# A change to a kernel

A Trainium2 kernel in raw Bass. Each change is traced through the code before it is run; then its result is given, and at the end why.

## The inputs

The reference program's inputs, by name, type and shape:

~~~text
x: float32 [625, 1024]
src: int32 [20625]
dst: int32 [20625]
edge_type_8: int32 [20625]
L0_gnn_weight: float32 [8, 1024, 1024]
L0_gnn_root: float32 [1024, 1024]
L0_gnn_bias: float32 [1024]
L0_gnn_w_gate: float32 [2048, 1024]
L0_gnn_b_gate: float32 [1024]
L0_ffn_weight_int8: int8 [1024, 1024]
L0_ffn_weight_scale: float32 [1024, 1]
L0_ffn_bias: float32 [1024]
L1_gnn_W: float32 [1024, 1024]
L1_gnn_b: float32 [1024]
L1_ffn_router_w: float32 [1024, 8]
L1_ffn_w1: float32 [8, 1024, 256]
L1_ffn_b1: float32 [8, 256]
L1_ffn_w2: float32 [8, 256, 1024]
L1_ffn_b2: float32 [8, 1024]
L1_ffn_sw1: float32 [1024, 256]
L1_ffn_sb1: float32 [256]
L1_ffn_sw2: float32 [256, 1024]
L1_ffn_sb2: float32 [1024]
~~~

## The kernel

This version passes the check below. Parts that the changes do not touch are left out, as marked.

~~~python
from contextlib import ExitStack
import numpy as np
import concourse.bass as bass
from concourse import mybir
F32 = mybir.dt.float32
F32R = mybir.dt.float32r
BF16 = mybir.dt.bfloat16
I32 = mybir.dt.int32
I8 = mybir.dt.int8
ALU = mybir.AluOpType
ACT = mybir.ActivationFunctionType
AX = mybir.AxisListType.X
N, D, R, E = 625, 1024, 8, 20625
P, C = 125, 5
NPAD = 626
HV = ((0, 314), (314, 312))
RI = R * N
TILES = 165
TG = 5
TK = E // TILES
NG = TILES // TG
DUMMY = C * 128 * RI
ACCN = 128 * 25008
EARLIER = 1024.0
CAP = 196
HC = CAP // 2
# ... lines 27 to 32 left out
RT = 10
SW = 2048
NHE = 6
NB = 8
WINDOWS = (0, 4)
HALF = (slice(0, 512), slice(512, D))
# ... lines 39 to 41 left out
    def up(self, *events):
        self.n += self.step
        for ev in events:
            self.value_of[ev] = (self.sem, self.n)
        return self.sem, self.step
# ... lines 47 to 49 left out
    def wait_ge(self, sem, value):
        if self.had.get(id(sem), 0) < value:
            self.had[id(sem)] = value
            self.e.wait_ge(sem, value)
# ... lines 54 to 62 left out
class Banks:
# ... lines 64 to 66 left out
        self.turn, self.held, self.freed, self.of = 0, {}, [()] * NB, {}
    def take(self, name, *freed):
        while self.turn % NB in self.held.values():
            self.turn += 1
        b = self.turn % NB
        self.turn += 1
        self.held[name] = self.of[name] = b
        old = self.freed[b]
        self.freed[b] = freed or old
        return b, old
    def drop(self, *names):
        for name in names:
            del self.held[name]
def gnn_ffn_kernel(nc, x, src, dst, typ, w_root, w_rel, w_gate, w_gnn, w_e1, w_e2, w_s1, w_s2, w_int8,
# ... lines 81 to 83 left out
    eod = nc.dram_tensor("eo_scratch", (NS7 + 128, D), F32, kind="Internal").ap()
    keyd = nc.dram_tensor("key_scratch", (TILES, 128), F32, kind="Internal").ap()
# ... lines 86 to 89 left out
    with ExitStack() as ctx:
# ... lines 91 to 103 left out
        xTh = sb("xTh", [128, 8, NPAD], F32R)
        xTl = sb("xTl", [128, 8, NPAD], F32R)
        sb("holex", [128, 2 * C * D - 16 * NPAD], F32)
        Uw = sb("U", [128, C, D], F32)
# ... lines 108 to 110 left out
        EOs = sb("EOs", [HC, 3, D], F32, phx)
# ... lines 112 to 115 left out
        BAw = sb("BA", [128, D], F32)
        BBw = sb("BB", [128, D], F32)
        U, XL, BA, BB = Uw[0:P], XLw[0:P], BAw[0:P], BBw[0:P]
        ident = sb("ident", [128, 128], F32)
        identb = sb("identb", [128, 128], BF16)
        onesf = sb("onesf", [128, 128], F32)
        ones2 = sb("ones2", [P, 2], F32R)
# ... lines 123 to 140 left out
        ps = ctx.enter_context(nc.psum_tensor("ps", [128, NB, 512], F32))
# ... lines 142 to 150 left out
        er = [sb(f"er{i}", [TK, TILES], I32, ph0) for i in range(3)]
        kr = sb("kr", [TK, TILES], F32, ph0)
        kc = sb("kc", [128, TILES], F32, ph0)
        krT = sb("krT", [128, 2, 128], F32, ph0)
# ... lines 155 to 161 left out
        Z = sb("Z", [128, ACCN // 2048], F32, ph0)
        sb("hole0", [128, 1960], F32, ph0)
        Hp = sb("Hp", [128, NHE, 2, 512], F32R, ph0)
# ... lines 165 to 214 left out
        def count(name, step=1):
            counts.append(Count(ctx.enter_context(nc.semaphore(name)), value_of, step))
            return counts[-1]
        def at(*event):
            return value_of[event] if known else value_of.get(event, (None, 0))
        product = count("products_done")
        a_hi, v_lo, p_lo = count("act_high_parts"), count("dve_low_parts"), count("pool_low_parts")
        a_row, v_row, p_row = count("act_done"), count("dve_done"), count("pool_done")
        a_out, v_out = count("act_evicted"), count("dve_evicted")
        f_pe, f_dve = count("many_products"), count("many_dve")
# ... lines 225 to 230 stand in the diff
        d_kr = [count(f"key_rows{i}", 16) for i in range(4)]
        d_acc = count("adj_added", 16)
        d_he = [count(f"h_out{i}", 16) for i in range(NHE)]
        d_adj = [count(f"adj_in{i}", 16) for i in range(2)]
        d_h = [count(f"h_in{i}", 16) for i in range(RT)]
        d_xl = count("x_again", 16)
        d_fa, d_fh, d_gr = (count(f"{n}", 16) for n in ("many_adj", "many_h", "rest_in"))
        d_sm, d_b2, d_w8 = count("router_in", 16), count("b2_in", 16), count("int8_in", 16)
        d_lane = count("lanes_padded", 16)
        d_sc = count("slots_filled", 16)
        d_xe = [count(f"slots_in{i}", 16) for i in range(4)]
        d_eo = [count(f"expert_out{i}", 16) for i in range(3)]
        d_g = [count(f"expert_back{i}", 16) for i in range(2 * C)]
        d_out = count("out_stored", 16)
        banks = Banks()
        groups, tiles, tile = [], [], {}
        def group(source, rows, *names):
            for t, name in enumerate(names):
                tile[name] = len(tiles)
                tiles.append((len(groups), t, rows))
            groups.append((source, rows, len(names)))
        for q in range(4):
            group(w_root[q], 128, *[("root", q // 2, q % 2 * 4 + t) for t in range(4)])
        for q in range(4 * R):
            group(w_rel[q], 128, *[("rel", q // 4, q % 4 // 2, q % 2 * 4 + t) for t in range(4)])
        for hf in range(2):
# ... lines 257 to 263 left out
        for hf in range(2):
# ... lines 265 to 277 left out
        unit_tile = lambda unit, hf, k: tile[("root", hf, k) if unit == 0 else ("rel", unit - 1, hf, k) if unit <= R else ("zx", hf, k)]
        G0, S1 = tile["gnn", 0, 0], tile["s1", 0]
        pool_lo = [*range(G0 + 2, G0 + 10)]
        def places(i):
            g, t, rows = tiles[i]
            return stage[0:rows, g % 2, t * 512:(t + 1) * 512], rh[0:rows, i % RT, :], rl[0:rows, i % RT, :]
        def high_parts(e, on, to, split):
            for i in range(split[0], min(to, len(tiles))):
                if tiles[i][0] is None:
                    continue
                s, h, _ = places(i)
                on.wait_ge(*at("loaded", tiles[i][0]))
# ... lines 290 to 307 left out
        x_stat = lambda k, c: (xTh[:, k, c * P:(c + 1) * P], xTl[:, k, c * P:(c + 1) * P])
# ... lines 309 to 312 left out
        adjacency = lambda r: accd[0:DUMMY, :].rearrange("(c p f) o -> p c (f o)", c=C, p=128)[:, :, r * N:(r + 1) * N]
        acr = [a[:].rearrange("p (c i) -> p c i", c=C) for a in acb]
        keep = [sm[:, 7, :], sm[:, 4, :]]
        whole, rest = whole_[:, 0:C, 0:N], rest_[:, 0:C, 0:N]
# ... lines 317 to 319 left out
        gathered = [Uw[:, i, :] for i in range(C)] + [G[:, i, :] for i in range(7, 10)] + [BAw[:], BBw[:]]
        own_order = [(0, 0), (1, 0), (0, 1), (1, 1), (2, 0), (2, 1), (3, 0), (3, 1), (4, 0), (4, 1)]
        xe_row = lambda n, j: (2 * (n % 2) + j, n * CAP + j * HC)
        own_tile = lambda j, hf: len(tiles) + 2 * j + hf
# ... lines 324 to 329 stand in the diff
                source, rows, n = groups[g]
                name = next(k for k, i in tile.items() if tiles[i][0] == g)
                if g >= 2:
                    for i in range(len(tiles)):
                        if tiles[i][0] == g - 2:
                            on.wait_ge(*at("hi", i))
                            on.wait_ge(*at("lo", i))
                if name[0] == "gate" and g <= tiles[tile["gate", 0, 4]][0]:
                    on.wait_ge(*at("zx copied", 1))
                if g in (tiles[tile["e1", 2, 0]][0], tiles[tile["e2", 0, 0, 0]][0]):
# ... lines 340 to 353 stand in the diff
            def adjacency_in(r):
                on.wait_ge(*at("added", TILES - 1))
# ... lines 356 to 360 left out
            def h_in(r, hf):
                for k in range(C):
                    i = tile["h", r, hf, k]
# ... lines 364 to 370 stand in the diff
                    e.dma_start(*zeros[g - 12]).then_inc(*d_slot.up(("slot zero",)))
            h_in(0, 0)
# ... lines 373 to 375 left out
            for r in range(1, R):
# ... lines 377 to 380 left out
                if r == 2:
                    on.wait_ge(*at("unit", R + 1, 1, C - 1))
# ... lines 383 to 397 left out
            load(first("gnn", 1, 0))
            load(first("gnn", 1, 4))
            on.wait_ge(*at("ffn scaled", C - 1, 1))
            e.dma_start(BAw[:], nbias.partition_broadcast(128)).then_inc(*d_ba.up(("nbias",)))
            for g in range(first("s1", 0), first("s1", 0) + 9):
                load(g)
# ... lines 404 to 418 stand in the diff
                    for rows in (slice(0, 112), slice(112, P)):
                        e.dma_start(out_v[rows, c, HALF[hf]], X[rows, c, HALF[hf]]).then_inc(*d_out.up(("out",)))
            on.wait_ge(*at("out"))
        def tensor(e, on):
            def turn(name, c, source, *ready):
                for q in range(2):
                    b, freed = banks.take((name, "turn", c, q), (name, "lo", c, q))
                    for ev in (*ready, *freed):
                        on.wait_ge(*at(*ev))
                    on.wait_ge(*at("ident"))
# ... lines 429 to 431 left out
                    ins.then_inc(*product.up((name, "turned", c, q)))
                    banks.drop((name, "turn", c, q))
            def three(b, i, stats, first, last):
                rows = tiles[i][2]
# ... lines 436 to 441 left out
            def by_tile(name, first, K, stat, freed, ready=(), also=None):
                took = [banks.take((*name, c), freed(c)) for c in range(C)]
                for k in range(K):
                    for c, (b, old) in enumerate(took):
                        on.wait_ge(*at("lo", first + k))
                        for ev in (*ready, *(old if k == 0 else ())):
                            on.wait_ge(*at(*ev))
                        ins = three(b, first + k, stat(k, c), k == 0, k == K - 1)
                        if k == K - 1:
                            ins.then_inc(*product.up((*name, c), *([("used", first + k)] if c == C - 1 else [])))
                        elif c == C - 1:
                            ins.then_inc(*product.up(("used", first + k)))
                    if also:
                        also(k)
                banks.drop(*[(*name, c) for c in range(C)])
            def by_chunk(name, first, K, stat, freed, ready, between, middle):
                took = [banks.take((*name, c), freed(c)) for c in range(C)]
                for c, (b, old) in enumerate(took):
                    for k in range(K):
                        on.wait_ge(*at("lo", first + k))
                        for ev in (*ready(c), *(old if k == 0 else ())):
                            on.wait_ge(*at(*ev))
                        ins = three(b, first + k, stat(k, c), k == 0, k == K - 1)
                        if k == K - 1:
                            ins.then_inc(*product.up((*name, c), *([("used", first + k)] if c == C - 1 else [])))
                        elif c == C - 1:
                            ins.then_inc(*product.up(("used", first + k)))
                        if k == K // 2:
                            middle(c)
                    between(c)
# ... lines 472 to 485 stand in the diff
                    freed = lambda c, unit=unit, hf=hf: ("u" if unit == 0 else "he", unit, c, hf) if unit else ("u", 0, c, hf)
                    first = unit_tile(unit, hf, 0)
                    if unit == 0 and hf == 0:
                        by_chunk(("unit", 0, 0), first, 8, x_stat, freed, lambda c: (("n1", "lo", c, 1),), nothing,
# ... lines 490 to 496 stand in the diff
                b, freed = banks.take(("counts", r), ("numbers", r))
                on.wait_ge(*at("sources summed", r))
                on.wait_ge(*at("ones2"))
                for ev in freed:
                    on.wait_ge(*at(*ev))
                for c in range(C):
                    ins = e.matmul(ps[0:P, b, 2 * c:2 * c + 2], Sr[:, r % 2, c * P:(c + 1) * P], ones2[:], start=True, stop=True)
                ins.then_inc(*product.up(("counts", r)))
                banks.drop(("counts", r))
            def most_turned(k):
                if k == 3:
# ... lines 508 to 511 left out
                    e.transpose(ps[0:1, b, 0:P], qs[:, 4:5], ident[0:P, 0:P]).then_inc(*product.up(("most turned",)))
# ... lines 513 to 531 left out
            by_chunk(("gate", 0), tile["gate", 0, 0], 8, u_stat, lambda c: ("z", 0, c), lambda c: (("un", "lo", c, 1),),
                     lambda c: u_turn(C - 1) if c == 0 else None, nothing)
            end_chunks(("gate", 0))
            by_chunk(("gate", 1), tile["gate", 1, 0], 8, u_stat, lambda c: ("z", 1, c), lambda c: (), nothing, nothing)
# ... lines 536 to 643 left out
            def expert_turn(n):
                for j in range(2):
                    q, _ = xe_row(n, j)
# ... lines 647 to 765 left out
        def many_products(e, on, freed):
            for ev in [*many_starts, *freed]:
                on.wait_ge(*at(*ev))
            for r in range(R):
# ... lines 770 to 781 left out
                for hf in range(2):
                    for way in (5, 6):
                        edges = acb[1][0:P, :] if way == 5 else Ar[:, 0, :, :].rearrange("p c i -> p (c i)").bitcast(F32)
# ... lines 785 to 812 left out
        def scalar(e, on):
            split = [0]
            highs = lambda to: high_parts(e, on, to, split)
            def root(name, c):
                on.wait_ge(*at(name, "mv", c))
                on.wait_ge(*at("eps"))
                e.activation(sm[:, 0, c:c + 1], mv[:, c, 1:2], ACT.Sqrt, bias=epst[:, 0:1]).then_inc(*a_row.up((name, "root", c)))
            def norm(name, c, *ready):
                on.wait_ge(*at(name, "shift", c))
                for ev in ready:
                    on.wait_ge(*at(*ev))
                e.activation(U[:, c, :], X[:, c, :], ACT.Identity, bias=sm[:, 2, c:c + 1], scale=sm[:, 3, c:c + 1]).then_inc(*a_row.up((name, "norm", c)))
            def turned(name, c, th, *over):
                for q in range(2):
                    b = banks.of[name, "turn", c, q]
                    on.wait_ge(*at(name, "turned", c, q))
                    for ev in over:
# ... lines 830 to 840 stand in the diff
                    on.wait_ge(*at("equal", g - 4))
                e.dma_start(KR[:, g % 4, :], keyflat[g * TG * 128:(g + 1) * TG * 128].partition_broadcast(128)).then_inc(*d_kr[g % 4].up(("kr", g)))
            def adjacency_copy(r):
# ... lines 844 to 848 left out
                    on.wait_ge(*at("zx copied", 0))
                if r >= 2:
# ... lines 851 to 886 stand in the diff
                    if unit and unit <= R:
                        for c in range(C):
                            on.wait_ge(*at("unit", unit, hf, c))
                            if s + c >= NHE:
                                on.wait_ge(*at("he slot", s + c - NHE))
                            on.wait_ge(*at("rows below"))
                            e.copy(Hp[0:P, (s + c) % NHE, 0, :], ps[0:P, banks.of["unit", unit, hf, c], :]).then_inc(*a_out.up(("he high", unit, c, hf)))
                        for c in range(C):
                            on.wait_ge(*at("he", unit, c, hf))
                            e.dma_start(h_part(unit - 1, hf, c), Hp[:, s % NHE, :, :].bitcast(F32).rearrange("p a n -> p (a n)")).then_inc(
# ... lines 897 to 899 left out
            for hf in range(2):
                for c in range(C):
                    on.wait_ge(*at("he", R + 1, c, hf))
                    on.wait_ge(*at("unit", R + 1, 1, C - 1))
                    e.copy(ZX[:, c, HALF[hf]], zx_place(c, hf)).then_inc(*a_row.up(("zx copied", hf)))
# ... lines 905 to 912 left out
            highs(tile["gate", 0, 5])
# ... lines 914 to 916 left out
            highs(tile["gate", 0, 0] + RT)
# ... lines 918 to 920 left out
            for c in range(C):
                on.wait_ge(*at("un", "turned", c, 1))
                e.activation(U[:, c, :], U[:, c, :], ACT.Tanh).then_inc(*a_row.up(("tanh", c)))
            for c in range(C):
                on.wait_ge(*at("spread", R - 1, 1, C - 1))
                on.wait_ge(*at("xn", c))
                e.activation(X[:, c, :], XL[:, c, :], ACT.Identity, bias=mv[:, c, 0:1], scale=keep[1][:, c:c + 1]).then_inc(*a_row.up(("x plus xn", c)))
            highs(tile["gate", 1, 0] + RT)
            on.wait_ge(*at("degree"))
            e.activation(deg[:, 1, :], deg[:, 0, :], ACT.Sqrt).then_inc(*a_row.up(("degree root",)))
            for c in range(C):
                root("n2", c)
# ... lines 933 to 935 left out
            for k in range(1, 8):
                on.wait_ge(*at("w8"))
                on.wait_ge(*at("gate", 1, C - 1))
                e.copy(Wb[:, k, :], w8(k)).then_inc(*a_row.up(("wb", k)))
            for c in (1, 3, 4):
# ... lines 941 to 947 stand in the diff
                    turned("n3", c - 2, xTh)
                on.wait_ge(*at("adj turned", c))
                for n, (i, j) in enumerate(swaps(c)):
                    e.copy(part_of(AT, j, i), ps[0:P, banks.of["adj turn", c, n // 4], n % 4 * P:n % 4 * P + P]).then_inc(*a_out.up(("at", c)))
                root("n3", c)
                if c < C - 1:
                    norm("n3", c)
            def g_high(c, hf):
                on.wait_ge(*at("g", c, hf))
                on.wait_ge(*at("inverse root"))
                on.wait_ge(*at("ffn", C - 1, 1))
                e.activation(gh[:, c, HALF[hf]], U[:, c, HALF[hf]], ACT.Copy, scale=deg[:, 3, c:c + 1]).then_inc(*a_row.up(("g high", c, hf)))
# ... lines 960 to 999 left out
            def routed_out(n):
                for t in range(4):
                    highs(tile["e2", n, t // 2, t % 2] + RT)
                if n == 7:
                    for hf in range(2):
                        for j in range(2):
# ... lines 1006 to 1008 left out
                            e.copy(rh[0:HC, i % RT, :], ps[0:HC, banks.of["out", 7, j, hf], :]).then_inc(*a_out.up(("own high", j, hf)))
                    return
                for j in range(2):
                    m = 2 * n + j
                    for hf in range(2):
# ... lines 1014 to 1016 left out
                        if m >= 3:
                            on.wait_ge(*at("eo out", (m - 3) // 2, (m - 3) % 2))
                        e.copy(EOs[:, m % 3, HALF[hf]], ps[0:HC, banks.of["out", n, j, hf], :]).then_inc(*a_out.up(("eo", n, j, hf)))
            logits(0)
            turned("n4", C - 2, xTh)
            turned("n4", C - 1, xTh)
            logits(1)
            on.wait_ge(*at("b2"))
            e.copy(b2s[:], EOs[0:K2, 0, :]).then_inc(*a_row.up(("b2 high",)))
            on.wait_ge(*at("centred"))
            e.activation(ga[2][:], ga[1][:], ACT.Exp).then_inc(*a_row.up(("exp",)))
# ... lines 1028 to 1036 stand in the diff
            for n in range(6):
                routed_in(n + 1)
                slots(n + 2)
                if n == 4:
# ... lines 1041 to 1043 left out
                    for j in range(2):
                        e.copy(S7[:, j, 0:4 * P], ps[0:HC, banks.of["s7", j], 0:4 * P]).then_inc(*a_out.up(("S7", j)))
                    e.copy(S7[:, :, 4 * P:N], ps[0:HC, banks.of["s7", 2], 0:2 * P].rearrange("p (j n) -> p j n", j=2)).then_inc(*a_out.up(("S7", 2)))
# ... lines 1047 to 1050 left out
        def vector(e, on):
            split = [0]
            lows = lambda to: low_parts(e, on, to, split, v_lo)
# ... lines 1054 to 1078 left out
            def turned(name, c, th, tl):
                for q in range(2):
                    b = banks.of[name, "turn", c, q]
                    h, l = (t[:, 4 * q:4 * q + 4, c * P:(c + 1) * P] for t in (th, tl))
                    on.wait_ge(*at(name, "hi", c, q))
                    e.tensor_tensor(l, ps[:, b, 0:4 * P].rearrange("p (k n) -> p k n", k=4), h.bitcast(F32), ALU.subtract).then_inc(
                        *v_out.up((name, "lo", c, q)))
            def n1(c):
                stats("n1", c, 0, U, ("x", c))
                stats("n1", c, 1, U)
                begin("n1", c)
                finish("n1", c, U, False)
            def key_window(g):
                cols = slice(g * TG, (g + 1) * TG)
                on.wait_ge(*at("kr", g))
                on.wait_ge(*at("key columns"))
                on.wait_ge(*at("later"))
                if g:
                    on.wait_ge(*at("cnt", g - 1))
                for j in range(TG):
                    t, j0 = g * TG + j, (TG - 1 - j) * 128
                    e.scalar_tensor_tensor(out=EQ[:, j, :], in0=KR[:, g % 4, :], scalar=kc[:, t:t + 1], in1=later[:, j0:j0 + TG * 128],
                                           op0=ALU.is_equal, op1=ALU.mult).then_inc(*v_row.up(("equal", g)))
                on.wait_ge(*at("equal", g))
                e.tensor_reduce(cnt[:, cols], EQ[:], AX, ALU.add).then_inc(*v_row.up(("cnt", g)))
                on.wait_ge(*at("kd"))
                on.wait_ge(*at("cnt", g))
                e.scalar_tensor_tensor(out=kd1[:, cols], in0=cnt[:, cols], scalar=EARLIER, in1=kd1[:, cols], op0=ALU.is_lt, op1=ALU.mult).then_inc(
                    *v_row.up(("kd first", g)))
                on.wait_ge(*at("kd first", g))
                e.tensor_tensor(idx[:, cols], kd1[:, cols], dum[:], ALU.add).then_inc(*v_row.up(("idx", g)))
# ... lines 1110 to 1118 stand in the diff
            e.tensor_scalar(k, er[0][:], float(P), None, ALU.is_ge).then_inc(*v_row.up(("chunk of source", 1)))
            for c in range(2, C):
                on.wait_ge(*at("chunk of source", c - 1))
                e.scalar_tensor_tensor(out=k, in0=er[0][:], scalar=float(c * P), in1=k, op0=ALU.is_ge, op1=ALU.add).then_inc(
                    *v_row.up(("chunk of source", c)))
            on.wait_ge(*at("chunk of source", C - 1))
            e.scalar_tensor_tensor(out=kr[:], in0=k, scalar=float(128 - P), in1=er[0][:], op0=ALU.mult, op1=ALU.add).then_inc(*v_row.up(("key row",)))
            on.wait_ge(*at("key row"))
            e.scalar_tensor_tensor(out=kr[:], in0=kr[:], scalar=float(RI), in1=er[1][:], op0=ALU.mult, op1=ALU.add).then_inc(
                *v_row.up(("key place",)))
            on.wait_ge(*at("key place"))
            e.scalar_tensor_tensor(out=k, in0=er[2][:], scalar=float(N), in1=kr[:], op0=ALU.mult, op1=ALU.add).then_inc(
                *v_row.up(("key columns",)))
            on.wait_ge(*at("key columns"))
# ... lines 1133 to 1168 stand in the diff
                                *v_out.up(("he", unit, c, hf)))
                            s += 1
                        else:
                            on.wait_ge(*at("unit", unit, hf, c))
# ... lines 1173 to 1175 left out
                            e.tensor_tensor(zx_place(c, hf), ps[0:P, b, :], BB[:, HALF[hf]], ALU.add).then_inc(*v_out.up(("he", unit, c, hf)))
            def sources_summed(r):
                on.wait_ge(*at("adj", r))
                on.wait_ge(*at("added", TILES - 1))
# ... lines 1180 to 1240 left out
            lows(tile["gate", 0, 5])
# ... lines 1242 to 1249 left out
            lows(tile["gate", 0, 0] + RT)
# ... lines 1251 to 1260 left out
                e.tensor_tensor(ZX[:, c, HALF[0]], ps[0:P, banks.of["gate", 0, c], :], ZX[:, c, HALF[0]], ALU.add).then_inc(*v_out.up(("z", 0, c)))
# ... lines 1262 to 1264 left out
            lows(tile["gate", 1, 0] + RT)
# ... lines 1266 to 1275 left out
                e.tensor_tensor(U[:, c, HALF[1]], ps[0:P, banks.of["gate", 1, c], :], U[:, c, HALF[1]], ALU.mult).then_inc(*v_out.up(("z", 1, c)))
                on.wait_ge(*at("z", 1, c))
                on.wait_ge(*at("x plus z", c))
                e.tensor_tensor(X[:, c, HALF[1]], X[:, c, HALF[1]], U[:, c, HALF[1]], ALU.add).then_inc(*v_row.up(("x1", c, 1)))
# ... lines 1280 to 1475 left out
            on.wait_ge(*at("comb"))
            e.tensor_copy(combh[:], comb[:, :, 0:9]).then_inc(*v_row.up(("comb high",)))
# ... lines 1478 to 1483 stand in the diff
                for cc in range(C):
                    on.wait_ge(*at("x plus fbias", cc))
                e.tensor_scalar(BB[:, c * CAP:(c + 1) * CAP], BA[:, 0:CAP], p7[:, c:c + 1], None, ALU.is_equal).then_inc(*v_row.up(("T7",)))
            for hf in range(2):
                for c in range(C):
# ... lines 1489 to 1491 left out
                    e.scalar_tensor_tensor(out=X[:, c, HALF[hf]], in0=ps[0:P, banks.of["shared", hf, c], :], scalar=0.1, in1=X[:, c, HALF[hf]],
                                           op0=ALU.mult, op1=ALU.add).then_inc(*v_out.up(("y shared", c, hf)))
            def second_biases(hf, chunks):
                for c in chunks:
                    on.wait_ge(*at("b2", c, hf))
                    on.wait_ge(*at("y shared", c, hf))
                    e.tensor_tensor(X[:, c, HALF[hf]], X[:, c, HALF[hf]], ps[0:P, banks.of["b2", c, hf], :], ALU.add).then_inc(*v_out.up(("y b2", c, hf)))
            def slots(n):
                for j in range(2):
                    for k4 in range(2):
                        ks, cols = slice(4 * k4, 4 * k4 + 4), slice(j * HC, (j + 1) * HC)
                        on.wait_ge(*at("xeh", n, j, k4))
                        e.tensor_tensor(xel[:, n % 2, ks, cols], ps[:, banks.of["slots", n, j, k4], 0:4 * HC].rearrange("p (k n) -> p k n", k=4),
                                        xeh[:, n % 2, ks, cols].bitcast(F32), ALU.subtract).then_inc(*v_out.up(("xel", n, j, k4)))
# ... lines 1506 to 1509 left out
            def routed_out(n):
                for t in range(4):
                    lows(tile["e2", n, t // 2, t % 2] + RT)
            def combine(c, k):
# ... lines 1514 to 1517 left out
                if k:
                    on.wait_ge(*at("y back", c, 0))
# ... lines 1520 to 1525 stand in the diff
            for n in range(6):
                routed_in(n + 1)
# ... lines 1528 to 1535 left out
            for hf in range(2):
                combine(hf, 1 - hf)
                for j in range(2):
                    i = own_tile(j, hf)
                    on.wait_ge(*at("own high", j, hf))
                    e.tensor_tensor(rl[0:HC, i % RT, :], ps[0:HC, banks.of["out", 7, j, hf], :], rh[0:HC, i % RT, :].bitcast(F32), ALU.subtract).then_inc(
# ... lines 1542 to 1598 left out
        def pool(e, on):
            split = [0]
            lows = lambda to: low_parts(e, on, to, split, p_lo)
            loose = dict(allow_small_or_imprecise_dtypes=True)
            e.memset(onesf[:], 1.0).then_inc(*p_row.up(("ones",)))
            on.wait_ge(*at("ones"))
            e.affine_select(out=ident[:], in_=onesf[:], pattern=[[-1, 128]], compare_op=ALU.is_equal, fill=0.0, base=0,
                            channel_multiplier=1).then_inc(*p_row.up(("ident",)))
            e.memset(Z[:], 0.0).then_inc(*p_row.up(("Z",)))
            e.memset(later[:], 1.0).then_inc(*p_row.up(("later ones",)))
            on.wait_ge(*at("later ones"))
# ... lines 1610 to 1612 left out
            e.affine_select(out=triu[:], in_=onesf[:], pattern=[[1, 128]], compare_op=ALU.is_gt, fill=0.0, base=0,
                            channel_multiplier=-1).then_inc(*p_row.up(("triu",)))
            e.iota(wt8[:], pattern=[[-1, 8]], base=8, channel_multiplier=0, **loose).then_inc(*p_row.up(("wt8",)))
            e.iota(dms7[:], pattern=[[0, 1]], base=NS7, channel_multiplier=1, **loose).then_inc(*p_row.up())
# ... lines 1617 to 1622 stand in the diff
            for n in range(TILES):
                on.wait_ge(*at("idx", n // TG))
# ... lines 1625 to 1630 left out
            for c in range(C):
                on.wait_ge(*at("total", R - 1))
                e.tensor_tensor(part_of(Atot, c, c), part_of(Atot, c, c), ident[0:P, 0:P], ALU.add).then_inc(*p_row.up(("self loops",)))
# ... lines 1634 to 1636 left out
            for c in range(C):
                on.wait_ge(*at("gap", c))
                on.wait_ge(*at("zx copied", 1))
                e.tensor_tensor(ZX[:, c, HALF[1]], ZX[:, c, HALF[1]], U[:, c, HALF[1]], ALU.mult).then_inc(*p_row.up(("zx gap", c)))
# ... lines 1641 to 1646 left out
                e.tensor_tensor(X[:, c, HALF[0]], X[:, c, HALF[0]], U[:, c, HALF[0]], ALU.add).then_inc(*p_row.up(("x1", c, 0)))
# ... lines 1648 to 1671 left out
            e.iota(BA[:, 0:CAP], pattern=[[1, CAP]], base=NS7, channel_multiplier=0, **loose).then_inc(*p_row.up(("slot numbers",)))
            for c in range(C):
                for k in range(2):
# ... lines 1675 to 1678 left out
                    e.indirect_dma_start(xed, bass.IndirectOffsetOnAxis(ap=SI[:, k, c:c + 1], axis=0), Uw[:, c, :], None).then_inc(*d_sc.up(("filled",)))
            def slots_in(n):
                for j in range(2):
                    q, row = xe_row(n, j)
                    on.wait_ge(*at("filled"))
                    if n >= 2:
                        on.wait_ge(*at("slots turned", n - 2, j, 1))
# ... lines 1686 to 1691 stand in the diff
                    on.wait_ge(*at("eo out", n, j))
                for ev in (("slots turned", 6, 1, 1), ("slots turned", 7, 1, 1), ("in", 8, 1, 1, 3), ("T7 turned",), ("SI7",), ("slot zero",)):
                    on.wait_ge(*at(*ev))
                e.indirect_dma_start(g, None, eod, bass.IndirectOffsetOnAxis(ap=SI7[:, k, c:c + 1], axis=0)).then_inc(*d_g[i].up(("back", i)))
# ... lines 1696 to 1735 left out
        def _(eng):
            tensor(eng, Waiter(eng))
        @block.sync
        def _(eng):
            sync(eng, Waiter(eng))
        @block.gpsimd
        def _(eng):
            pool(eng, Waiter(eng))
        @block.scalar
        def _(eng):
            scalar(eng, Waiter(eng))
        @block.vector
        def _(eng):
# ... lines 1749 to 1759 left out
    def up(w):
        return w.reshape(-1, 8, 128, 256).transpose(0, 2, 1, 3).reshape(-1, 128, 2048)
# ... lines 1762 to 1765 left out
    for row in (0, 32, 64):
# ... lines 1767 to 1792 left out
~~~

## The check

Each version is built for the chip and then run in the instruction-level simulator with its race detector on. The run must end, and the outputs must be finite and agree with the reference within bounds. A version can fail by a data race, a semaphore race, a deadlock, NaN or inf, wrong values, a read of memory that it has not written, or a refusal by the build. The simulator fills memory that was never written with NaN and refuses most reads of bytes that still belong to an earlier tile.

## Change 1, to the kernel above

~~~diff
--- before.py
+++ after.py
@@ -225,6 +225,7 @@
         g_pe, g_dve = count("rest_products"), count("rest_dve")
         d_group = [count(f"weights{i}", 16) for i in range(2)]
         d_x = [count(f"x_in{c}", 16) for c in range(C)]
+        d_below = count("rows_below", 16)
         d_edge, d_key = count("edges_in", 16), count("keys_out", 16)
         d_ba, d_bb = count("row_a_in", 16), count("row_b_in", 16)
         d_zero, d_slot = count("adj_zeroed", 16), count("slots_zeroed", 16)
@@ -324,6 +325,12 @@
         def x_rows(e, to, c, landed, event):
             for r0, r1 in ((0, 128),) if c < C - 1 else ((0, 112), (112, P)):
                 e.dma_start(to[r0:r1, c, :], x[c * P + r0:c * P + r1, :]).then_inc(*landed.up(*([event] if r1 >= P else [])))
+        def expert_store(e, on, n):
+            for j in range(2):
+                s, (_, row) = (2 * n + j) % 3, xe_row(n, j)
+                for hf in range(2):
+                    on.wait_ge(*at("eo", n, j, hf))
+                e.dma_start(eod[row:row + HC, :], EOs[:, s, :]).then_inc(*d_eo[s].up(("eo out", n, j)))
         h_last = [("h_out", R - 1, hf, c) for hf in range(2) for c in range(C)]
         def sync(e, on):
             def load(g):
@@ -340,14 +347,17 @@
                     on.wait_ge(*at("slots_in", 0, 1))
                 e.dma_start(stage[0:rows, g % 2, 0:n * 512], source).then_inc(*d_group[g % 2].up(("loaded", g)))
             first = lambda *name: tiles[tile[name]][0]
-            for i, a in enumerate((src, dst, typ)):
-                e.dma_start(er[i][:], a.rearrange("(p t) -> p t", p=TK)).then_inc(*d_edge.up(("edges",)))
             x_rows(e, Uw, 0, d_x[0], ("x", 0))
             load(0)
-            x_rows(e, Uw, 2, d_x[2], ("x", 2))
-            x_rows(e, Uw, 4, d_x[4], ("x", 4))
+            x_rows(e, Uw, 1, d_x[1], ("x", 1))
             load(1)
+            for c in range(2, C):
+                x_rows(e, Uw, c, d_x[c], ("x", c))
             e.dma_start(BAw[:], rbias.partition_broadcast(128)).then_inc(*d_ba.up(("rbias",)))
+            load(2)
+            on.wait_ge(*at("Z"))
+            for s in range(NHE):
+                e.dma_start(Hp[P:128, s, :, :].bitcast(F32).rearrange("p a n -> p (a n)"), Z[0:128 - P, 0:D]).then_inc(*d_below.up(("rows below",)))
             e.dma_start(BBw[:], gbias.partition_broadcast(128)).then_inc(*d_bb.up(("gbias",)))
             on.wait_ge(*at("Z"))
             e.dma_start(Uw[P:128, C - 1, :], Z[0:128 - P, 0:D]).then_inc(*d_lane.up(("lanes of none",)))
@@ -364,7 +374,7 @@
                     on.wait_ge(*at("h_out", r, hf, k))
                     on.wait_ge(*at("used", i - RT))
                     e.dma_start(ring[:, i % RT, :, :].bitcast(F32).rearrange("p a n -> p (a n)"), h_part(r, hf, k)).then_inc(*d_h[i % RT].up(("lo", i)))
-            for g in range(2, first("gate", 0, 0)):
+            for g in range(3, first("gate", 0, 0)):
                 load(g)
                 if 12 <= g < 12 + len(zeros):
                     on.wait_ge(*at("Z"))
@@ -404,15 +414,9 @@
                 if g == first("s1", 0) + 1:
                     on.wait_ge(*at("gnn end"))
                     e.dma_start(EOs[0:K2, 0, :], b2).then_inc(*d_b2.up(("b2",)))
-            for n in range(7):
-                for j in range(2):
-                    s, (_, row) = (2 * n + j) % 3, xe_row(n, j)
-                    for hf in range(2):
-                        on.wait_ge(*at("eo", n, j, hf))
-                    e.dma_start(eod[row:row + HC, :], EOs[:, s, :]).then_inc(*d_eo[s].up(("eo out", n, j)))
-                for g in range(first("s1", 0) + 9 + 2 * n, first("s1", 0) + 11 + 2 * n):
-                    if g < len(groups):
-                        load(g)
+            for g in range(first("s1", 0) + 9, len(groups)):
+                load(g)
+            expert_store(e, on, 6)
             for c in range(C):
                 for hf in range(2):
                     on.wait_ge(*at("y own", c, hf))
@@ -472,14 +476,16 @@
             def end_chunks(name):
                 banks.drop(*[(*name, c) for c in range(C)])
             nothing = lambda c: None
-            b, freed = banks.take(("keys",), ("key rows",))
-            on.wait_ge(*at("key columns"))
-            on.wait_ge(*at("ident"))
-            for ev in freed:
-                on.wait_ge(*at(*ev))
-            e.transpose(ps[:, b, 0:128], kc[:, 0:128], ident[:]).then_inc(*product.up())
-            e.transpose(ps[0:TILES - 128, b, 128:256], kc[:, 128:TILES], ident[:]).then_inc(*product.up(("keys turned",)))
-            banks.drop(("keys",))
+            def keys_turned(k):
+                if k == 1:
+                    b, freed = banks.take(("keys",), ("key rows",))
+                    on.wait_ge(*at("key columns"))
+                    on.wait_ge(*at("ident"))
+                    for ev in freed:
+                        on.wait_ge(*at(*ev))
+                    e.transpose(ps[:, b, 0:128], kc[:, 0:128], ident[:]).then_inc(*product.up())
+                    e.transpose(ps[0:TILES - 128, b, 128:256], kc[:, 128:TILES], ident[:]).then_inc(*product.up(("keys turned",)))
+                    banks.drop(("keys",))
             turn("n1", 0, U, ("n1", "norm", 0))
             for unit in range(R + 2):
                 for hf in range(2):
@@ -490,7 +496,7 @@
                                  lambda c: turn("n1", c + 1, U, ("n1", "norm", c + 1)) if c + 1 < C else None)
                         end_chunks(("unit", 0, 0))
                     else:
-                        by_tile(("unit", unit, hf), first, 8, x_stat, freed)
+                        by_tile(("unit", unit, hf), first, 8, x_stat, freed, (), None if unit else keys_turned)
             u_turn = lambda c: turn("un", c, U, ("u", R, c, 0), ("u", R, c, 1))
             a_stat = lambda r: lambda k, c: (Ar[:, r % 2, k, c * P:(c + 1) * P], None)
             def counts(r):
@@ -830,11 +836,11 @@
                         on.wait_ge(*at(*ev))
                     e.copy(th[:, 4 * q:4 * q + 4, c * P:(c + 1) * P], ps[:, b, 0:4 * P].rearrange("p (k n) -> p k n", k=4)).then_inc(
                         *a_out.up((name, "hi", c, q)))
-            def pads(name, *ready):
+            def pads(name, how, *ready):
                 for t in (xTh, xTl):
                     for ev in ready:
                         on.wait_ge(*at(*ev))
-                    e.activation(t[:, :, N:NPAD], onesf[:, 0:8].unsqueeze(2), ACT.Copy, scale=0.0).then_inc(*a_row.up((name,)))
+                    e.activation(t[:, :, N:NPAD], onesf[:, 0:8].unsqueeze(2), how, scale=0.0).then_inc(*a_row.up((name,)))
             def key_rows(g):
                 on.wait_ge(*at("keys out"))
                 if g >= 4:
@@ -851,36 +857,38 @@
                     on.wait_ge(*at("spread", r - 2, 1, C - 1))
                     on.wait_ge(*at("sources summed", r - 2))
                 e.copy(Ar[:, r % 2, :, :].rearrange("p c i -> p (c i)"), acb[r % 2][0:P, :]).then_inc(*a_row.up(("adj", r)))
-            for c in (1, 3):
-                x_rows(e, Uw, c, d_x[c], ("x", c))
-            pads("pad", ("ones",))
-            b = banks.of["keys",]
-            on.wait_ge(*at("keys turned"))
-            e.copy(krT[:, 0, :], ps[:, b, 0:128]).then_inc(*a_out.up())
-            e.copy(krT[0:TILES - 128, 1, :], ps[0:TILES - 128, b, 128:256]).then_inc(*a_out.up(("key rows",)))
-            on.wait_ge(*at("key rows"))
-            e.dma_start(keyd[0:128, :], krT[:, 0, :]).then_inc(*d_key.up())
-            e.dma_start(keyd[128:TILES, :], krT[0:TILES - 128, 1, :]).then_inc(*d_key.up(("keys out",)))
+            for i, a in enumerate((src, dst, typ)):
+                e.dma_start(er[i][:], a.rearrange("(p t) -> p t", p=TK)).then_inc(*d_edge.up(("edges",)))
+            pads("pad", ACT.Sqrt, ("ones",))
             root("n1", 0)
+            highs(4)
             turned("n1", 0, xTh, ("pad",))
-            highs(4)
-            for g in range(4):
-                key_rows(g)
             root("n1", 1)
             highs(8)
-            root("n1", 2)
             for c in range(C):
                 if c + 1 < C:
                     turned("n1", c + 1, xTh)
-                if c + 3 < C:
-                    root("n1", c + 3)
-            g, s = 1, 0
+                if c + 2 < C:
+                    root("n1", c + 2)
+                if c == 2:
+                    highs(RT)
+            g, s = 0, 0
             for unit in range(R + 2):
                 for hf in range(2):
                     if unit or hf:
                         for k in range(8):
                             highs(unit_tile(unit, hf, k) + RT)
-                            if k in WINDOWS and g < NG:
+                            if unit == 0 and k == 2:
+                                b = banks.of["keys",]
+                                on.wait_ge(*at("keys turned"))
+                                e.copy(krT[:, 0, :], ps[:, b, 0:128]).then_inc(*a_out.up())
+                                e.copy(krT[0:TILES - 128, 1, :], ps[0:TILES - 128, b, 128:256]).then_inc(*a_out.up(("key rows",)))
+                                on.wait_ge(*at("key rows"))
+                                e.dma_start(keyd[0:128, :], krT[:, 0, :]).then_inc(*d_key.up())
+                                e.dma_start(keyd[128:TILES, :], krT[0:TILES - 128, 1, :]).then_inc(*d_key.up(("keys out",)))
+                            if unit == 0 and 4 <= k < 7:
+                                key_rows(k - 4)
+                            if unit and k in WINDOWS and g < NG:
                                 if g + 3 < NG:
                                     key_rows(g + 3)
                                 g += 1
@@ -941,7 +949,7 @@
                 on.wait_ge(*at("q inverse"))
                 on.wait_ge(*at("row max", c))
                 e.activation(U[:, c, :], U[:, c, :], ACT.Identity, bias=magt[:, 0:1], scale=qs[:, 3:4]).then_inc(*a_row.up(("q magic", c)))
-            pads("pad again", ("x1", C - 1, 0), ("x1", C - 1, 1))
+            pads("pad again", ACT.Copy, ("x1", C - 1, 0), ("x1", C - 1, 1))
             for c in range(C):
                 highs(G0 + 2 + 2 * min(c + 1, 4))
                 if c > 1:
@@ -1028,9 +1036,11 @@
             highs(S1 + RT)
             silu(8, 0, hsm, ("gnn end",))
             silu(8, 1, hsm, ("gnn end",))
+            highs(S1 + RT + 4)
             on.wait_ge(*at("comb turned"))
             e.copy(cT[:, 0:4 * P], ps[0:K2, banks.of["comb", 0], 0:4 * P]).then_inc(*a_out.up(("cT half", 0)))
             e.copy(cT[:, 4 * P:N], ps[0:K2, banks.of["comb", 1], 0:P]).then_inc(*a_out.up(("cT half", 1), ("cT",)))
+            highs(S1 + RT + 6)
             slots(0)
             slots(1)
             routed_in(0)
@@ -1110,9 +1120,26 @@
             e.memset(epst[:], EPS).then_inc(*v_row.up())
             e.memset(magt[:], MAGIC).then_inc(*v_row.up(("eps",)))
             e.memset(kc[96:128, :], float(DUMMY + TG * 128)).then_inc(*v_row.up(("keys of none",)))
-            e.memset(Hp[96:128, :, :, :].bitcast(F32), 0.0).then_inc(*v_row.up(("rows below",)))
-            on.wait_ge(*at("ones"))
-            e.tensor_copy(ones2[:], onesf[0:P, 0:2]).then_inc(*v_row.up(("ones2",)))
+            def root_out(hf, c):
+                on.wait_ge(*at("unit", 0, hf, c))
+                on.wait_ge(*at("rbias"))
+                on.wait_ge(*at("n1", "turned", c, 1))
+                e.tensor_tensor(U[:, c, HALF[hf]], ps[0:P, banks.of["unit", 0, hf, c], :], BA[:, HALF[hf]], ALU.add).then_inc(*v_out.up(("u", 0, c, hf)))
+            n1(0)
+            lows(2)
+            turned("n1", 0, xTh, xTl)
+            lows(4)
+            n1(1)
+            lows(8)
+            for c in range(C):
+                if c + 1 < C:
+                    turned("n1", c + 1, xTh, xTl)
+                if c + 2 < C:
+                    n1(c + 2)
+                if c == 2:
+                    lows(RT)
+                if c:
+                    root_out(0, c - 1)
             on.wait_ge(*at("edges"))
             on.wait_ge(*at("keys of none"))
             k = kc[0:TK, :]
@@ -1133,36 +1160,25 @@
             on.wait_ge(*at("dum"))
             e.tensor_tensor(kd1[:].rearrange("p (g t) -> p g t", t=TG), kc[:].rearrange("p (g t) -> p g t", t=TG),
                             dum[:].unsqueeze(1).broadcast_to([128, NG, TG]), ALU.subtract).then_inc(*v_row.up(("kd",)))
-            n1(0)
-            turned("n1", 0, xTh, xTl)
-            lows(4)
-            n1(1)
-            lows(8)
-            n1(2)
-            for c in range(C):
-                if c + 1 < C:
-                    turned("n1", c + 1, xTh, xTl)
-                if c + 3 < C:
-                    n1(c + 3)
+            root_out(0, C - 1)
             on.wait_ge(*at("ident"))
             e.tensor_copy(identb[:], ident[:]).then_inc(*v_row.up(("identb",)))
-            key_window(0)
-            g, s = 1, 0
+            on.wait_ge(*at("ones"))
+            e.tensor_copy(ones2[:], onesf[0:P, 0:2]).then_inc(*v_row.up(("ones2",)))
+            g, s = 0, 0
             for unit in range(R + 2):
                 for hf in range(2):
                     if unit or hf:
                         for k in range(8):
                             lows(unit_tile(unit, hf, k) + RT)
-                            if k in WINDOWS and g < NG:
+                            if unit and k in WINDOWS and g < NG:
                                 key_window(g)
                                 g += 1
                     for c in range(C):
                         b = banks.of["unit", unit, hf, c]
                         if unit == 0:
-                            on.wait_ge(*at("unit", 0, hf, c))
-                            on.wait_ge(*at("rbias"))
-                            on.wait_ge(*at("n1", "turned", C - 1, 1))
-                            e.tensor_tensor(U[:, c, HALF[hf]], ps[0:P, b, :], BA[:, HALF[hf]], ALU.add).then_inc(*v_out.up(("u", 0, c, hf)))
+                            if hf:
+                                root_out(1, c)
                         elif unit <= R:
                             on.wait_ge(*at("he high", unit, c, hf))
                             e.tensor_tensor(Hp[0:P, s % NHE, 1, :], ps[0:P, b, :], Hp[0:P, s % NHE, 0, :].bitcast(F32), ALU.subtract).then_inc(
@@ -1478,6 +1494,7 @@
             e.tensor_copy(comb[:, :, 32:41], comb[:, :, 0:9]).then_inc(*v_row.up())
             on.wait_ge(*at("comb high"))
             e.tensor_tensor(comb[:, :, 64:K2], comb[:, :, 0:9], combh[:].bitcast(F32), ALU.subtract).then_inc(*v_row.up(("comb low",)))
+            lows(S1 + RT + 4)
             for c in range(C):
                 on.wait_ge(*at("p7"))
                 on.wait_ge(*at("slot numbers"))
@@ -1520,6 +1537,7 @@
                 e.scalar_tensor_tensor(out=X[:, c, :], in0=gathered[2 * c + k][0:P], scalar=gs[:, 5 + k, c:c + 1], in1=X[:, c, :],
                                        op0=ALU.mult, op1=ALU.add).then_inc(*v_row.up(("y back", c, k)))
             second_biases(0, range(C))
+            lows(S1 + RT + 6)
             slots(0)
             slots(1)
             routed_in(0)
@@ -1617,6 +1635,7 @@
             e.iota(dms[:], pattern=[[128, 2 * C]], base=NS, channel_multiplier=1, **loose).then_inc(*p_row.up(("dms",)))
             for c in range(C):
                 on.wait_ge(*at("x", c))
+            on.wait_ge(*at("loaded", 1))
             for place in adj_zeros:
                 on.wait_ge(*at("Z"))
                 e.dma_start(place, Z[:]).then_inc(*d_zero.up(("adj zero",)))
@@ -1686,6 +1705,10 @@
                     e.dma_start(U[0:HC, q, :], xed[row:row + HC, :]).then_inc(*d_xe[q].up(("slots_in", n, j)))
             for n in range(8):
                 slots_in(n)
+                if n > 3:
+                    expert_store(e, on, n - 4)
+            expert_store(e, on, 4)
+            expert_store(e, on, 5)
             for i, g in enumerate(gathered):
                 c, k = divmod(i, 2)
                 for n, j in ((5, 1), (6, 0), (6, 1)):
~~~

### Trace

1. The hunks, in order.
 - New semaphore `d_below`.
 - New helper `expert_store` (reads `EOs`, writes `eod`, ups `d_eo[s]`).
 - Sync start: edges removed, all `x` chunks, `load(2)`, and six DMAs of zeros into `Hp[125:128]`.
 - Weight loop starts at 3.
 - Sync tail: interleaved expert stores removed, only `expert_store(e, on, 6)` left.
 - PE: key transposes move to `keys_turned` in unit 0, half 1, k == 1.
 - Scalar: `pads` takes a function, edges are issued there, key rows move, `g` starts at 0.
 - More `highs`.
 - Vector: `Hp` memset removed, `root_out`, n1 ahead of the key arithmetic, windows from unit 1, more `lows`.
 - Pool: a wait on `("loaded", 1)`, and expert stores 0 to 5.

2. `Hp` rows. The removed memset covered partitions 96 to 127 and carried `("rows below",)`. Now six DMAs write `Hp[P:128, s, :, :]`, 3 partitions × 1024 floats each, from `Z[0:3, 0:1024]`; `Z` has 25008 × 128 / 2048 = 1563 columns, so it fits. Rows 0 to 124 are written by `e.copy(Hp[0:P, ...])` and its vector partner. Each DMA names the same event, so its value ends at 96, the full sum of six. Sync waits for `Z` first, and scalar waits for `rows below` before the copies. Every byte of a stored slot has a writer.

3. `x` loads. Chunks 0 to 3 get one DMA and 16; chunk 4 gets two, with the event on the second (32). Each has its own `d_x[c]`, all now on sync. Scalar's two loads are gone, and nothing in the diff still expects them.

4. Can `load(2)` stall sync? It waits for `hi` and `lo` of tiles 0 to 3. Scalar does `root("n1", 0)` then `highs(4)`; vector does `n1(0)`, `lows(2)`, `turned`, `lows(4)`. These need `x` 0 and load 0, issued earlier. Tiles 8 and 9 (`highs(RT)`, `lows(RT)` at c == 2) then come from group 2. No circle.

5. n1 pipeline, first trips. PE chunk 0 needs lo 0 to 7, and at k == 4 turns chunk 1. Scalar: `highs(8)`, `turned(1)`, `root(2)`. Vector: `lows(8)`, `turned(1)`, `n1(2)`, which needs root 2, issued after scalar's `turned(1)`. Chunk 2 repeats this with root 3. `root_out(0, c)` overwrites half of `U[:, c]`; PE's reads of it end at `("n1", "turned", c, 1)`, which it waits for. The old wait named chunk C-1, but only chunk c is overwritten.

6. Banks around the keys. Turn 0 takes banks 0, 1; the unit takes 2 to 6; the middle turns use 7,0 then 1,7 then 0,1 then 7,0. The counter is then 25: half 1 takes 1 to 5, and the keys take 6. Bank 6 last held unit (0, 0, c = 4), freed by `("u", 0, 4, 0)`. That is `root_out(0, C - 1)`, placed after vector's key arithmetic. Does that arithmetic need the transposed keys? The printed lines wait on `edges`, `keys of none`, `chunk of source`, `key row`, `key place`, `key columns` and `dum`, none of which PE produces; the producer of `dum` is not printed. PE waits for both events, so bank 6 has no conflict.

7. Key rows. Scalar at unit 0, half 1: k == 2 copies the keys after `keys turned` (PE k == 1); its preceding `highs(20)` needs used 9, signalled at k == 1 before the transposes. `key_rows` 0, 1, 2 follow at k = 4, 5, 6. From unit 1, scalar's window g issues `key_rows(g + 3)`, which for g = 1 waits `equal 0`, vector's window 0. Units 1 to 9 give 36 windows for 33 needed; window 32 lands in unit 9, half 0, k = 0. Covered.

8. `ACT.Sqrt` with scale 0.0 on ones: sqrt(0) = 0. The form without a bias is used already by `deg` and `Tanh`. The Trainium skill, in its ScalarE page, states func(scale * in + bias), so the pads remain zero.

9. Pool's `("loaded", 1)` wait wants 16 on `d_group[1]`. Load 3 raises that semaphore only after tiles 4 to 7 were split, hence after load 1. Another increment cannot meet it early.

10. Now `d_eo`. `up` does `self.n += self.step` and records `value_of[ev] = (self.sem, self.n)`, so an event's value follows the order in which the code is built, not the order on the chip. Before, sync alone raised `d_eo`, so both orders agreed. Now two engines do. The printed registration is tensor, then `@block.sync`, then `@block.gpsimd`, scalar, vector; scalar's use of `banks.of`, filled by tensor, fits that build order.

11. Values under that order. Sync's `expert_store(e, on, 6)`: m = 12 has s = 0, so `("eo out", 6, 0)` is 16 on `d_eo[0]`; m = 13 has s = 1, so `("eo out", 6, 1)` is 16 on `d_eo[1]`. Pool follows: on `d_eo[0]`, m = 0 is 32, m = 3 is 48, m = 6 is 64, m = 9 is 80. On `d_eo[1]`, m = 1 is 32, m = 4 is 48, and so on. `d_eo[2]`, pool only, is sound: m = 2 is 16.

12. Can anything supply the missing 16? Scalar's `routed_out(1)`, j = 1, is m = 3: `on.wait_ge(*at("eo out", (m - 3) // 2, (m - 3) % 2))` is `("eo out", 0, 0)`, that is `d_eo[0]` ≥ 32. On the chip pool's store of m = 0 has brought 16. The next additions to `d_eo[0]` are m = 3, which needs `("eo", 1, 1, hf)` from the very copy being held, and m = 12, for which sync waits `("eo", 6, 0, hf)`, later on the same scalar queue. Scalar holds at 16 of 32 for ever; pool then stops at `expert_store(1)`, and sync at store 6 or an earlier weight load.

13. Could the two-pass scheme (`known`) repair the values? The setup lines are not printed. The printed `up` and block order give the same count in a pass built that way, and nothing printed separates the two engines' shares.

14. Had the run passed that point, pool's gather wait for `("eo out", 6, 0)` would want just 16 and would pass on m = 0's store, exposing `eod` rows. The hang at m = 3 comes well before it.

15. Remaining places. Sync's tail loads only lose their interleaving, with `load` keeping its own waits. In pool, `expert_store(e, on, 0)` follows `slots_in(4)`, needing slots turned 2; scalar's `slots(2)` precedes `routed_out(0)` in the loop, as far as printed. The extra `highs` and `lows` to S1 + RT + 6 depend on PE lines not shown.

16. Weighing: the start of the kernel closes in the printed lines. The split of `d_eo` between sync and pool gives wait values in build order that the chip's order cannot reach. The stop is certain on any schedule, at scalar's fourth expert half, before the premature gather could race. The forecast is a deadlock.

Verdict before the run: it deadlocks (chance of passing: 8 in 100).

### Result

The version deadlocked.

~~~text
DeadlockException: Deadlock detected!
simulate(): machine quiescent with 38 timeline(s) still parked — deadlock:
  core 0 I-10947: parked on SemWait { wait: SyncWait { sync_type: semaphore, id: 163, ant_name: Some("expert_out0"), wait_mode: sem_ge_imm, wait_value: Some(32), wait_reg: None }, receive_overhead_ns: 8 }
  core 0 I-13665: parked on SemWait { wait: SyncWait { sync_type: semaphore, id: 101, ant_name: Some("act_high_parts"), wait_mode: sem_ge_imm, wait_value: Some(230), wait_reg: None }, receive_overhead_ns: 7 }
[cut]
~~~

## Trying a fix

Steps 10 to 12 found it: I-10947 is scalar's copy for m = 3, awaiting 32 on `expert_out0`, which holds 16. I-13665's 230 on `act_high_parts` is likely downstream; the message is cut. One engine must number all stores; pool already waits for every store before gathering.

~~~diff
--- before.py
+++ after.py
@@ -417,5 +417,4 @@
             for g in range(first("s1", 0) + 9, len(groups)):
                 load(g)
-            expert_store(e, on, 6)
             for c in range(C):
                 for hf in range(2):
@@ -1710,4 +1709,5 @@
             expert_store(e, on, 4)
             expert_store(e, on, 5)
+            expert_store(e, on, 6)
             for i, g in enumerate(gathered):
                 c, k = divmod(i, 2)
~~~

Pool alone now raises `d_eo`, so m = 0, 3, 6, 9, 12 give 16 to 80 in issue order, and each copy into a reused slot waits for its previous store. Store 6 precedes gathers that wait for it anyway, so no new circle appears. No semaphore or space is added. The remaining risk is a race or deadlock in the tail that the stop hid, partly in lines not printed. Chance of passing: 80 in 100.

The patched version passed the check.

The run confirms that the patch cures the fault in the simulator; the patched version was not run on a chip. It gives up sync's share, store 6. Four claims need correction. That `expert_out0` holds 16 is inferred in step 12; the message prints only the awaited 32. "One engine must number all stores" is too strong: what matters is the order of the increments on each semaphore, so another engine could issue some of the stores on semaphores of its own. "Pool already waits for every store" was not yet true: its wait for `("eo out", 6, 0)` wanted 16. That I-10947 is scalar's copy is only likely.

## Why change 1 failed

`up` does `self.n += self.step` as the program is built, and `at` turns an event into that total, so a wait value is right where no increment built after its event can stand in for one that it counts, and none that it counts has to come after the wait. The rule comes from the code. Before change 1, sync issued all the stores in n order, so the two orders agreed. A chip would hang too (not run), because every other increment of `d_eo[0]` stands behind the held copy, so none can supply the missing 16.

The trace in hindsight. The forecast was right. Steps 10 to 12 decided it, and they hold. The counter 25 and key bank 6, `highs(20)`, 36 windows for 33, and the `d_eo` values in step 11 were recounted and agree. Step 13's view that the `known` pass does not repair the values fits the 32 in the message and the cure by the patch; its setup lines are not printed. Steps 5, 6, 7 and 15 rest partly on left-out lines: the bodies of `stats`, `begin` and `finish`, which `n1` calls, the producer of `dum`, the `used` wait in `high_parts`, and the PE side. Step 14's second fault, the gather wait met by m = 0's store, was not reached. The patched version lacks it, since `("eo out", 6, 0)` is now 80 on `d_eo[0]`, the sum of all five stores from slot 0.

To carry over. When a change splits the increments of one counted semaphore between two engines, and wait values are totals assigned in build order, compare that order with the run order and check each wait against the increments that can precede it.
